# A change to a kernel

A Trainium2 kernel in Tile for eight cores. Each change is traced through the code before it is run; then its result is given, and at the end why.

## The inputs

From the reference program:

~~~python
kernel_name = 'mk_conv_attn_hybrid_d2_conv_nchw512_r2_9337fd'
~~~

The reference program's inputs, by name, type and shape, before any split over the cores:

~~~text
x: bfloat16 [4, 256, 32, 32]
L0_conv_gn_weight: bfloat16 [256]
L0_conv_gn_bias: bfloat16 [256]
L0_conv_qkv_w: bfloat16 [768, 256]
L0_conv_qkv_b: bfloat16 [768]
L0_conv_out_w: bfloat16 [256, 256]
L0_conv_out_b: bfloat16 [256]
L1_attn_qW1: bfloat16 [256, 256]
L1_attn_qW2: bfloat16 [256, 256]
L1_attn_kW1: bfloat16 [256, 256]
L1_attn_kW2: bfloat16 [256, 256]
L1_attn_vW1: bfloat16 [256, 256]
L1_attn_vW2: bfloat16 [256, 256]
L1_attn_aWq: bfloat16 [256, 256]
L1_attn_aWk: bfloat16 [256, 256]
L1_attn_aWv: bfloat16 [256, 256]
L1_attn_Wout: bfloat16 [256, 256]
L1_ffn_gate_w: bfloat16 [256, 8]
L1_ffn_w1: bfloat16 [8, 256, 1024]
L1_ffn_b1: bfloat16 [8, 1024]
L1_ffn_w2: bfloat16 [8, 1024, 256]
L1_ffn_b2: bfloat16 [8, 256]
L1_ffn_ln_g: bfloat16 [256]
L1_ffn_ln_b: bfloat16 [256]
~~~

## The kernel

This version passes the check below. Parts that the changes do not touch are left out, as marked.

~~~python
from contextlib import ExitStack
import numpy as np
import concourse.bass as bass
import concourse.tile as tile
from concourse import mybir
from concourse.replica_groups import get_cc_xor_peer_info, get_hbm_peer
BF = mybir.dt.bfloat16
FH = mybir.dt.float16
F32 = mybir.dt.float32
AF = mybir.ActivationFunctionType
OP = mybir.AluOpType
AX = mybir.AxisListType
PE_ENG = mybir.EngineType.PE
POOL = mybir.EngineType.Pool
ACT_ENG = mybir.EngineType.Activation
DVE_ENG = mybir.EngineType.DVE
SP_ENG = mybir.EngineType.SP
def input_shard_spec():
    return {"x": (("core_a", "core_b"), None, None, None)}
def kernel(tc, ins, outs):
    nc = tc.nc
    out = outs[0]
# ... lines 23 to 27 left out
    ):
# ... lines 29 to 33 left out
        ph = ph_stack.enter_context(tc.sbuf_pool(name="phase1", bufs=1))
        every = cp.tile([128, 2, 2, 8, 256], BF, name="every")
        q2_own = cp.tile([128, 2, 512], FH, name="q2_own")
        q2_peer = cp.tile([128, 2, 512], FH, name="q2_peer")
        op_own = cp.tile([128, 4, 256], FH, name="op_own")
        op_peer = cp.tile([128, 4, 256], FH, name="op_peer")
        ALL = {PE_ENG, ACT_ENG, DVE_ENG, POOL}
        ch = lambda a: slice(a * 128, (a + 1) * 128)
        x_sb = ph.tile([128, 2, 1024], BF, name="x_sb")
# ... lines 43 to 47 left out
        ca = np.concatenate([np.eye(128, dtype=np.float16), gm, np.tile(np.arange(8, dtype=np.float16), (128, 1)), np.stack([np.broadcast_to(np.arange(4), (128, 4)), np.broadcast_to(np.arange(1, 129)[:, None], (128, 4))], 2).reshape(128, 8).astype(np.float16), np.repeat(np.array([[128, 0], [1, 0], [0, 1], [0, 1]] + [[0, 0]] * 124, np.float16), 1, 1)], 1)
        ca_d = nc.inline_tensor(ca, name="ca_d")
        consta = cp.tile([128, 274], FH, name="consta")
        nc.sync.dma_start(out=consta[:], in_=ca_d[:, :])
        id_h = consta[:, 0:128]
        vec = cp.tile([128, 128], BF, name="vec")
        nc.vector.memset(vec[:], 0.0)
        vecb = cp.tile([128, 128], BF, name="vecb")
        nc.vector.memset(vecb[:], 0.0)
        dz = cp.tile([128, 512], BF, name="dz")
# ... lines 58 to 65 left out
        qkvw = ph.tile([128, 6, 256], BF, name="qkvw")
# ... lines 67 to 69 left out
        wo = ph.tile([128, 2, 256], BF, name="wo")
        mat = lambda k: ins[k][:, :].rearrange("(a p) c -> p a c", p=128)
        nc.sync.dma_start(out=wo[:], in_=mat("L0_conv_out_w"))
        x_own = ph.tile([128, 2, 512], BF, name="x_own")
        for z in range(2):
            nc.sync.dma_start(out=x_own[:, :, z * 256:(z + 1) * 256], in_=xv[:, :, bass.ds(half * 256 + z * 512, 256)])
        W = {}
        for k in ["aWq", "aWk", "qW2", "aWv", "Wout", "vW2", "qW1", "kW1", "vW1", "kW2"]:
            W[k] = ph.tile([128, 2, 256], BF, name="w_" + k)
            nc.sync.dma_start(out=W[k][:], in_=mat("L1_attn_" + k))
        gate = cp.tile([128, 2, 8], BF, name="gate")
        nc.sync.dma_start(out=gate[:], in_=mat("L1_ffn_gate_w"))
        cb = np.concatenate([np.triu(np.ones((128, 128), np.float16)), np.tile(np.arange(1, 1025, dtype=np.float16), (128, 1))], 1)
        cb_d = nc.inline_tensor(cb, name="cb_d")
        constb = cp.tile([128, 1152], FH, name="constb")
# ... lines 85 to 87 left out
        tri = constb[:, 0:128]
        iota = constb[:, 128:1152]
        w1 = cp.tile([128, 8, 2, 1024], BF, name="w1")
        w2 = cp.tile([128, 8, 8, 256], BF, name="w2")
        def load_w(e, k):
            if k == 0:
                nc.sync.dma_start(out=w1[:, e], in_=ins["L1_ffn_w1"][e].rearrange("(a p) f -> p a f", p=128))
            else:
                nc.sync.dma_start(out=w2[:, e], in_=ins["L1_ffn_w2"][e].rearrange("(a p) f -> p a f", p=128))
# ... lines 97 to 101 left out
        one_h = cp.tile([128, 128], FH, name="one_h")
        nc.gpsimd.memset(one_h[:], 1.0)
        nh4 = cp.tile([128, 2, 2], F32, name="nh4")
        nc.gpsimd.memset(nh4[:], -0.5)
        nhalf = cp.tile([128, 2], F32, name="nhalf")
# ... lines 107 to 112 left out
        def to_peer(dst, src, sem):
            for arm in tc.SwitchCoreId([POOL]):
                pi = get_hbm_peer(arm.pa)
                cc.remote_dma(dst, src, remote_sem=cc.sems[sem], pid=pi.peer_pid, routing_id=pi.peer_routing_id, dma_engine_mask=pi.peer_dma_mask)
        def evict(eng, o, i):
            if eng == "v":
                nc.vector.tensor_copy(out=o, in_=i)
            else:
                nc.scalar.copy(out=o, in_=i)
        def warm(n, cols=512):
            p = pss.tile([128, 512], F32, name="warm", tag="s")
            for _ in range(n):
                nc.tensor.matmul(p[:, 0:cols], dz[:, 0:128], dz[:, 0:cols], start=True, stop=True)
        def transpose_mat(src, name, eng="v", big=False):
            dst = ph.tile([128, 2, 256], BF, name=name)
            p = (psb if big else pss).tile([128, 2, 256], BF, name="tp", tag="b" if big else "s")
            for a in range(2):
                for b in range(2):
                    nc.tensor.transpose(p[:, b, ch(a)], src[:, a, ch(b)], id_b[:])
            evict(eng, dst[:], p[:])
            return dst
        def mm256(lhs, rhs, name, eng="a", dt=FH, big=False):
            dst = ph.tile([128, 2, 256], dt, name=name)
            p = (psb if big else pss).tile([128, 2, 256], F32, name="mp", tag="b" if big else "s")
            for a in range(2):
                for k in range(2):
                    nc.tensor.matmul(p[:, a, :], lhs(k, a), rhs(k), start=(k == 0), stop=(k == 1))
            evict(eng, dst[:], p[:])
            return dst
        man = ExitStack()
        man.enter_context(tc.manual_schedule(engines=ALL))
        warm(8)
        mv = cp.tile([128, 2, 2], F32, name="mv")
        bst = cp.tile([128, 2, 6], F32, name="bst")
        dz1 = cp.tile([128, 1], F32, name="dz1")
        nc.vector.memset(dz1[:], 0.0)
        junk = ph.tile([128, 1024], FH, name="junk")
        s2 = cp.tile([128, 2], F32, name="s2")
        nc.scalar.activation(dz1[:], dz1[:], AF.Exp)
        nc.scalar.activation(junk[:, 0:512], x_sb[:, 1, 0:512], AF.Identity, accum_out=s2[:, 0:1])
        nc.scalar.activation(junk[:, 0:512], x_sb[:, 1, 0:512], AF.Square, accum_out=s2[:, 1:2])
        mw = cp.tile([128, 2], F32, name="mw")
        bsw = cp.tile([128, 6], F32, name="bsw")
        id_b = cp.tile([128, 128], BF, name="id_b")
        grp = cp.tile([128, 128], F32, name="grp")
        e_iota = cp.tile([128, 8], F32, name="e_iota")
        for h in range(2):
            nc.vector.bn_stats(out=bst[:, h, :], in_=x_sb[:, 0, h * 512:(h + 1) * 512])
        nc.vector.bn_aggr(out=mv[:, 0, :], in_=bst[:].rearrange("p a b -> p (a b)"))
        nc.vector.bn_stats(out=bsw[:], in_=x_sb[:, 1, 512:1024])
        nc.vector.scalar_tensor_tensor(out=mv[:, 0, 1:2], in0=mv[:, 0, 0:1], scalar=mv[:, 0, 0:1], in1=mv[:, 0, 1:2], op0=OP.mult, op1=OP.add)
        nc.vector.bn_aggr(out=mw[:], in_=bsw[:])
        nc.vector.tensor_scalar(out=mv[:, 1, :], in0=s2[:], scalar1=1.0 / 1024, scalar2=None, op0=OP.mult)
# ... lines 166 to 170 left out
        cmat = cp.tile([4, 2], BF, name="cmat")
        nc.gpsimd.tensor_copy(out=cmat[:], in_=consta[0:4, 272:274])
        info_f = cp.tile([128, 256], BF, name="info")
# ... lines 174 to 176 left out
        vT = cp.tile([128, 16], F32, name="vT")
        vTb = cp.tile([128, 16], BF, name="vTb")
        gp = pss.tile([128, 2, 2], F32, name="gp", tag="s")
        nc.tensor.matmul(gp[:].rearrange("p a b -> p (a b)"), grp[:], mv[:].rearrange("p a b -> p (a b)"), start=True, stop=True)
        vp = pss.tile([128, 128], BF, name="vp", tag="s")
        nc.tensor.transpose(vp[:], vec[:], id_b[:])
        M = mm256(lambda k, a: qkvw[:, k, ch(a)], lambda k: qkvw[:, 2 + k, :], "M", "a")
        warm(3)
        gs = cp.tile([128, 2, 2], F32, name="gs")
        gv = cp.tile([128, 2], F32, name="gv")
# ... lines 187 to 192 left out
        wkb_p = pss.tile([128, 2], F32, name="wkb_p", tag="s")
# ... lines 194 to 196 left out
        wkb = cp.tile([128, 2], F32, name="wkb")
        nc.scalar.mul(wkb[:], wkb_p[:], 0.0625)
        gsc = cp.tile([128, 2], F32, name="gsc")
        gbi = cp.tile([128, 2], F32, name="gbi")
# ... lines 201 to 203 left out
        xo = ph.tile([128, 2, 512], FH, name="xo")
        def norm(c, sl):
            nc.vector.tensor_scalar(out=xo[:, c, sl], in0=x_own[:, c, sl], scalar1=gsc[:, c:c + 1], scalar2=gbi[:, c:c + 1], op0=OP.mult, op1=OP.subtract)
        qs = cp.tile([128, 2], F32, name="qs")
        qb = cp.tile([128, 2], F32, name="qb")
        gbh = cp.tile([128, 2], FH, name="gbh")
# ... lines 210 to 215 left out
        qm = ph.tile([128, 2, 512], FH, name="qm")
        def qm_mm(h):
            sl = slice(h * 256, (h + 1) * 256)
            for a in range(2):
                p = pss.tile([128, 256], F32, name="qp", tag="s")
                for k in range(2):
                    nc.tensor.matmul(p[:], M[:, k, ch(a)], xo[:, k, sl], start=(k == 0), stop=(k == 1))
                if a:
                    nc.vector.tensor_scalar(out=qm[:, a, sl], in0=p[:], scalar1=qs[:, a:a + 1], scalar2=qb[:, a:a + 1], op0=OP.mult, op1=OP.add)
                else:
                    nc.scalar.activation(qm[:, a, sl], p[:], AF.Identity, bias=qb[:, a:a + 1], scale=qs[:, a:a + 1])
        nc.vector.tensor_scalar(out=gbh[:], in0=gbi[:], scalar1=-1.0, scalar2=None, op0=OP.mult)
        qm_mm(0)
        WVO = mm256(lambda k, a: qkvw[:, 4 + k, ch(a)], lambda k: woT[:, k, :], "WVO", "a")
        for c in range(2):
            norm(c, slice(256, 512))
        WVOs = ph.tile([128, 2, 256], FH, name="WVOs")
# ... lines 233 to 235 left out
        V = ph.tile([128, 8, 256], FH, name="V")
        def Vmm(j, eng):
            p = pss.tile([128, 2, 256], F32, name="vpp", tag="s")
            for i in range(2):
                for k in range(2):
                    nc.tensor.matmul(p[:, i, :], x_sb[:, k, ch(2 * j + i)], WVOs[:, k, :], start=(k == 0), stop=(k == 1))
            evict(eng, V[:, 2 * j:2 * j + 2, :], p[:])
        xob = ph.tile([128, 2, 512], FH, name="xob")
        xTh = ph.tile([128, 4, 256], FH, name="xTh")
        obc = cp.tile([128, 2], F32, name="obc")
        def ob_mm():
            p = pss.tile([128, 2], F32, name="ob_p", tag="s")
            for a in range(2):
                for k in range(2):
                    nc.tensor.matmul(p[:, a:a + 1], woT[:, k, ch(a)], vTb[:, 8 + k:9 + k], start=(k == 0), stop=False)
                for k in range(2):
                    nc.tensor.matmul(p[:, a:a + 1], WVO[:, k, ch(a)], gbh[:, k:k + 1], start=False, stop=(k == 1))
            nc.vector.tensor_tensor(out=obc[:], in0=p[:], in1=vT[:, 10:12], op=OP.add)
            for c in range(2):
                nc.gpsimd.tensor_scalar(out=xob[:, c, :], in0=xo[:, c, :], scalar1=obc[:, c:c + 1], scalar2=None, op0=OP.add)
        def xT_mm():
            p = pss.tile([128, 4, 256], FH, name="xtp", tag="s")
            for i in range(4):
                for c in range(2):
                    nc.tensor.transpose(p[:, i, ch(c)], xob[:, c, ch(i)], id_h[:])
            nc.scalar.copy(out=xTh[:], in_=p[:])
        t = ph.tile([128, 4, 256], F32, name="t")
        tH = ph.tile([128, 4, 256], FH, name="tH")
        Ps, Zs, PTs, ms = {}, {}, {}, {}
        def S(i):
            sp = psb.tile([128, 1024], F32, name="sp", tag="b")
            for k in range(2):
                for h in range(2):
                    nc.tensor.matmul(sp[:, h * 512:(h + 1) * 512], qm[:, k, ch(i)], x_sb[:, k, h * 512:(h + 1) * 512], start=(k == 0), stop=(k == 1))
            nm = wk.tile([128, 1], F32, name="nm")
            nc.vector.tensor_reduce(out=nm[:], in_=sp[:], axis=AX.X, op=OP.max, negate=True)
            Ps[i] = (sp, nm)
        def E(i):
            sp, nm = Ps[i]
            P = ph.tile([128, 1024], FH, name="P", bufs=3)
            Z = wk.tile([128, 1], F32, name="Z", bufs=4)
            nc.scalar.activation(P[:], sp[:], AF.Exp, bias=nm[:], accum_out=Z[:])
            Ps[i], Zs[i] = P, Z
        def T(i):
            ps = [pss.tile([128, 4, 128], FH, name="ptp", tag="s") for _ in range(2)]
            PT = ph.tile([128, 8, 128], FH, name="PT", bufs=2)
            for j in range(8):
                nc.tensor.transpose(ps[j // 4][:, j % 4, :], Ps[i][:, ch(j)], id_h[:])
            nc.vector.tensor_copy(out=PT[:, 0:4], in_=ps[0][:])
            nc.scalar.copy(out=PT[:, 4:8], in_=ps[1][:])
            PTs[i] = PT
        def O(i):
            op = pss.tile([128, 256], F32, name="op", tag="s")
            for j in range(8):
                nc.tensor.matmul(op[:], PTs[i][:, j, :], V[:, j, :], start=(j == 0), stop=(j == 7))
            rz = wk.tile([128, 1], F32, name="rz")
            nc.vector.reciprocal(out=rz[:], in_=Zs[i][:])
            nc.vector.scalar_tensor_tensor(out=t[:, i, :], in0=op[:], scalar=rz[:], in1=xTh[:, i, :], op0=OP.mult, op1=OP.add)
            s6 = wk.tile([128, 6], F32, name="s6a")
            m2 = wk.tile([128, 2], F32, name="m2a", bufs=4)
            nc.vector.bn_stats(out=s6[:], in_=t[:, i, :])
            nc.vector.bn_aggr(out=m2[:], in_=s6[:])
            r = wk.tile([128, 1], F32, name="ra", bufs=4)
# ... lines 299 to 301 left out
        xl = ph.tile([128, 2, 512], FH, name="xl")
        xts = {}
        def L(i):
            m2, r = ms[i]
            xt = wk.tile([128, 256], FH, name="xt")
            nc.vector.tensor_scalar(out=xt[:], in0=t[:, i, :], scalar1=m2[:, 0:1], scalar2=r[:], op0=OP.subtract, op1=OP.mult)
            xts[i] = xt
            nc.gpsimd.tensor_copy(out=tH[:, i, :], in_=t[:, i, :])
        def X(i):
            xp = pss.tile([128, 2, 128], FH, name="xp", tag="s")
            for c in range(2):
                nc.tensor.transpose(xp[:, c, :], xts[i][:, ch(c)], id_h[:])
            nc.scalar.copy(out=xl[:, :, ch(i)], in_=xp[:])
        W1h = {}
        def halve():
            for k in ("qW1", "kW1", "vW1"):
                W1h[k] = ph.tile([128, 2, 256], BF, name="h_" + k)
                nc.gpsimd.tensor_scalar(out=W1h[k][:], in0=W[k][:], scalar1=0.5, scalar2=None, op0=OP.mult)
# ... lines 320 to 335 left out
        R = mm256(lambda k, a: aqT[:, k, ch(a)], lambda k: akT[:, k, :], "R")
# ... lines 337 to 346 left out
        QR = mm256(lambda k, a: q2T[:, k, ch(a)], lambda k: R[:, k, :], "QR", big=True)
        AO = mm256(lambda k, a: avT[:, k, ch(a)], lambda k: W["Wout"][:, k, :], "AO", big=True)
# ... lines 349 to 353 left out
        vbp = psb.tile([128, 128], BF, name="vbp", tag="b")
        nc.tensor.transpose(vbp[:], vecb[:], id_b[:])
        vTB = cp.tile([128, 128], F32, name="vTB")
        nc.scalar.copy(out=vTB[:], in_=vbp[:])
        gatef = cp.tile([128, 2, 8], FH, name="gatef")
        for c in range(2):
            nc.gpsimd.tensor_scalar(out=gatef[:, c, :], in0=gate[:, c, :], scalar1=vTB[:, 10 + c:11 + c], scalar2=None, op0=OP.mult)
        bb = cp.tile([128, 2, 128], BF, name="bb")
# ... lines 362 to 365 left out
        hs = {k: ph.tile([128, 2, 512], FH, name="hh_" + k) for k in ("qW1", "kW1", "vW1")}
        silus = {}
        def silu_mm(k, h, big=False):
            sl = slice(h * 256, (h + 1) * 256)
            p = (psb if big else pss).tile([128, 2, 256], F32, name="hp", tag="b" if big else "s")
            for a in range(2):
                for c in range(2):
                    nc.tensor.matmul(p[:, a, :], W1h[k][:, c, ch(a)], xl[:, c, sl], start=(c == 0), stop=(c == 1))
            th = ph.tile([128, 2, 256], F32, name="th", bufs=4)
            nc.scalar.activation(th[:], p[:], AF.Tanh)
            silus[k, h] = (th, p)
        def silu_out(k, h):
            th, p = silus[k, h]
            nc.vector.scalar_tensor_tensor(out=hs[k][:, :, h * 256:(h + 1) * 256], in0=th[:], scalar=1.0, in1=p[:], op0=OP.add, op1=OP.mult)
        qps = {}
        def q_mm(h, a):
            sl = slice(h * 256, (h + 1) * 256)
            if a == 0:
                qps[h] = psb.tile([128, 2, 256], F32, name="qqp", tag="b")
            n = 0
            for src, wt in ((xl, R), (hs["qW1"], QR)):
                for k in range(2):
                    nc.tensor.matmul(qps[h][:, a, :], wt[:, k, ch(a)], src[:, k, sl], start=(n == 0), stop=(n == 3))
                    n += 1
            if a:
                nc.scalar.copy(out=q2_own[:, :, sl], in_=qps[h][:])
        k_own = ph.tile([128, 2, 512], FH, name="k_own")
        v_own = ph.tile([128, 4, 256], FH, name="v_own")
        def k_mm(h):
            sl = slice(h * 256, (h + 1) * 256)
            p = pss.tile([128, 2, 256], F32, name="kp", tag="s")
            for a in range(2):
                for k in range(2):
                    nc.tensor.matmul(p[:, a, :], W["kW2"][:, k, ch(a)], hs["kW1"][:, k, sl], start=(k == 0), stop=(k == 1))
            nc.vector.tensor_tensor(out=k_own[:, :, sl], in0=p[:], in1=xl[:, :, sl], op=OP.add)
        def v_mm(h, eng):
            p = ps2.tile([128, 2, 256], F32, name="vv", tag="o", bufs=2)
            for q in range(2):
                n = 0
                for src, wt in ((xl, AO), (hs["vW1"], VAO)):
                    for k in range(2):
                        nc.tensor.matmul(p[:, q, :], src[:, k, ch(2 * h + q)], wt[:, k, :], start=(n == 0), stop=(n == 3))
                        n += 1
            evict(eng, v_own[:, 2 * h:2 * h + 2, :], p[:])
        silu_mm("qW1", 0)
        silu_mm("kW1", 0)
        VAO = mm256(lambda k, a: v2T[:, k, ch(a)], lambda k: AO[:, k, :], "VAO", big=True)
# ... lines 413 to 436 left out
        gc_p = pss.tile([128, 8], F32, name="gc_p", tag="s")
        for k in range(2):
            nc.tensor.matmul(gc_p[:], bb[:, k, :], gate[:, k, :], start=(k == 0), stop=(k == 1))
        gc = cp.tile([128, 8], F32, name="gc")
        nc.scalar.copy(out=gc[:], in_=gc_p[:])
        gn_p = pss.tile([128, 8], F32, name="gn_p", tag="s")
        for k in range(2):
            nc.tensor.matmul(gn_p[:], one_h[:], gatef[:, k, :], start=(k == 0), stop=(k == 1))
        gn_sum = cp.tile([128, 8], F32, name="gn_sum")
        nc.scalar.mul(gn_sum[:], gn_p[:], -1.0 / 256)
        gatec = cp.tile([128, 2, 8], FH, name="gatec")
        nc.gpsimd.tensor_tensor(out=gatec[:], in0=gatef[:], in1=gn_sum[:].rearrange("p (o e) -> p o e", o=1).to_broadcast([128, 2, 8]), op=OP.add)
        ps_stack.close()
        ps2 = ps_stack.enter_context(tc.psum_pool(name="ps2", bufs=4, reuse_waits="tile"))
        P1 = ph.tile([128, 4, 1024], FH, name="P1")
        vs = ph.tile([128, 4, 256], FH, name="vs")
        sps = {}
        def s1_own(j):
            sps[j] = ps2.tile([128, 1024], F32, name="sp1", tag="b", bufs=3)
            for k in range(2):
                nc.tensor.matmul(sps[j][:, 0:512], k_own[:, k, ch(j)], q2_own[:, k, :], start=(k == 0), stop=(k == 1))
        def s1_peer_mm(j):
            for k in range(2):
                nc.tensor.matmul(sps[j][:, 512:1024], k_own[:, k, ch(j)], q2_peer[:, k, :], start=(k == 0), stop=(k == 1))
        def s1_exp(j):
            p = sps[j]
            nm = wk.tile([128, 1], F32, name="nm1")
            nc.vector.tensor_reduce(out=nm[:], in_=p[:], axis=AX.X, op=OP.max, negate=True)
            Z = wk.tile([128, 1], F32, name="Z1", bufs=4)
            nc.scalar.activation(P1[:, j, :], p[:], AF.Exp, bias=nm[:], accum_out=Z[:])
            return Z
        def vscale(j, Z):
            nc.vector.tensor_scalar(out=vs[:, j, :], in0=v_own[:, j, :], scalar1=Z[:], scalar2=None, op0=OP.mult)
        def zrec(Z):
            nc.vector.reciprocal(out=Z[:], in_=Z[:])
        og = {}
        def oj(w, j, blocks=range(4)):
            for i in blocks:
                if j == 0 and i % 2 == 0:
                    og[w, i // 2] = ps2.tile([128, 2, 256], F32, name="og%d" % w, tag="bo"[w], bufs=(3, 2)[w])
                q = 512 * (1 - w) + i * 128
                nc.tensor.matmul(og[w, i // 2][:, i % 2, :], P1[:, j, q:q + 128], vs[:, j, :], start=(j == 0 and i % 2 == 0), stop=(w == 0 and j == 3), skip_group_check=True)
# ... lines 479 to 503 left out
        for i in range(2):
            h = slice(2 * i, 2 * i + 2)
            evict("av"[i], op_own[:, h, :], og[0, i][:])
            to_peer(op_peer[:, h, :], op_own[:, h, :], 1 + i)
        def tadd(pr):
            for i in range(2):
                nc.tensor.matmul(og[1, pr][:, i, :], id_h[:], tH[:, 2 * pr + i, :], start=False, stop=False, skip_group_check=True)
# ... lines 511 to 515 left out
        un = cp.tile([128, 4, 256], FH, name="un")
        th2 = cp.tile([128, 4, 256], FH, name="th2")
        s6b = cp.tile([128, 4, 6], F32, name="s6b")
        m2b = cp.tile([128, 4, 2], F32, name="m2b")
        rb = cp.tile([128, 4, 2], F32, name="rb")
        res = cp.tile([128, 4, 256], FH, name="res")
        l = cp.tile([128, 4, 8], F32, name="l")
        m8 = cp.tile([128, 4, 8], F32, name="m8")
        mi = cp.tile([128, 4, 8], mybir.dt.uint32, name="mi")
        eq = cp.tile([128, 4, 2, 8], FH, name="eq")
        sel = cp.tile([128, 4, 8], FH, name="sel")
        lp = {}
        def ID(pr):
            for i in (2 * pr, 2 * pr + 1):
                nc.tensor.matmul(og[1, pr][:, i % 2, :], id_h[:], op_peer[:, i, :], start=False, stop=True, skip_group_check=True)
        def A(pr):
            cs = (2 * pr, 2 * pr + 1)
            ps = slice(2 * pr, 2 * pr + 2)
            for i in cs:
                nc.scalar.copy(out=th2[:, i, :], in_=og[1, pr][:, i % 2, :])
            for i in cs:
                nc.vector.bn_stats(out=s6b[:, i, :], in_=th2[:, i, :])
            for i in cs:
                nc.vector.bn_aggr(out=m2b[:, i, :], in_=s6b[:, i, :])
            nc.vector.tensor_scalar(out=rb[:, ps, 0], in0=m2b[:, ps, 1], scalar1=1.0 + 1e-5, scalar2=1e-10, op0=OP.mult, op1=OP.add)
            nc.gpsimd.tensor_tensor(out=rb[:, ps, 0], in0=rb[:, ps, 0], in1=nhalf[:], op=OP.pow)
        xu = cp.tile([128, 4, 2, 128], FH, name="xu")
        def U(pr):
            xp = ps2.tile([128, 2, 2, 128], FH, name="xp2", tag="b", bufs=3)
            for q in range(2):
                for c in range(2):
                    nc.tensor.transpose(xp[:, q, c, :], th2[:, 2 * pr + q, ch(c)], id_h[:])
            nc.scalar.copy(out=xu[:, 2 * pr:2 * pr + 2], in_=xp[:])
        def G(pr):
            lp[pr] = ps2.tile([128, 2, 8], F32, name="lp", tag="b", bufs=3)
            for q in range(2):
                for k in range(2):
                    nc.tensor.matmul(lp[pr][:, q, :], xu[:, 2 * pr + q, k, :], gatec[:, k, :], start=(k == 0), stop=(k == 1))
        def N(pr):
            ps = slice(2 * pr, 2 * pr + 2)
            nc.vector.scalar_tensor_tensor(out=nb[:, ps], in0=m2b[:, ps, 0], scalar=-1.0, in1=rb[:, ps, 0], op0=OP.mult, op1=OP.mult)
            for i in (2 * pr, 2 * pr + 1):
                nc.scalar.activation(un[:, i, :], th2[:, i, :], AF.Identity, scale=rb[:, i, 0:1], bias=nb[:, i:i + 1])
        nb = cp.tile([128, 4], F32, name="nb")
        ex = cp.tile([128, 4, 8], F32, name="ex")
        ew = cp.tile([128, 2, 4], F32, name="ew")
        b48 = lambda ap: ap.to_broadcast([128, 4, 8])
        def gate_w1():
            nc.vector.tensor_tensor(out=ex[:], in0=l[:], in1=b48(m8[:, :, 0:1]), op=OP.subtract)
            nc.vector.tensor_tensor(out=ew[:, 1, :], in0=m8[:, :, 1], in1=m8[:, :, 0], op=OP.subtract)
            nc.scalar.activation(ex[:], ex[:], AF.Exp)
            nc.scalar.activation(ew[:, 1, :], ew[:, 1, :], AF.Exp)
            nc.scalar.activation(dz1[:], dz1[:], AF.Gelu)
        def RT(pr):
            cs = (2 * pr, 2 * pr + 1)
            ps = slice(2 * pr, 2 * pr + 2)
            nc.vector.tensor_tensor(out=l[:, ps, :], in0=lp[pr][:], in1=rb[:, ps, 0:1].to_broadcast([128, 2, 8]), op=OP.mult)
            nc.vector.tensor_tensor(out=l[:, ps, :], in0=l[:, ps, :], in1=gc[:].rearrange("p (o e) -> p o e", o=1).to_broadcast([128, 2, 8]), op=OP.add)
            for i in cs:
                nc.vector.max(out=m8[:, i, :], in_=l[:, i, :])
            for i in cs:
                nc.vector.max_index(out=mi[:, i, :], in_max=m8[:, i, :], in_values=l[:, i, :])
            for k in range(2):
                nc.vector.tensor_tensor(out=eq[:, ps, k, :], in0=e_iota[:].rearrange("p (o e) -> p o e", o=1).to_broadcast([128, 2, 8]), in1=mi[:, ps, k:k + 1].to_broadcast([128, 2, 8]), op=OP.is_equal)
            nc.vector.tensor_tensor(out=sel[:, ps, :], in0=eq[:, ps, 0, :], in1=eq[:, ps, 1, :], op=OP.add)
        cc.wait_inc(cc.sems[1], 16, acquire=[op_peer[:, 0:2, :]])
        ID(0)
# ... lines 583 to 592 left out
        RT(0)
        N(0)
        N(1)
        RT(1)
        gate_w1()
        wm = ps2.tile([128, 512], F32, name="wm", tag="b", bufs=3)
        for _ in range(4):
            nc.tensor.matmul(wm[:], dz[:, 0:128], dz[:], start=True, stop=True)
        ps_stack.close()
        psf = ps_stack.enter_context(tc.psum_pool(name="psf", bufs=2, reuse_waits="tile"))
        ph_stack.close()
        ffn = ph_stack.enter_context(tc.sbuf_pool(name="ffn", bufs=1, reuse_waits="tile"))
        rkp = psf.tile([128, 4, 8], F32, name="rkp", tag="fin", bufs=1)
        ybuf = [ffn.tile([128, 1536], BF, name="ybuf%d" % c) for c in range(2)]
        ytmps = []
        for b in range(2):
            yt = [ffn.tile([128, 512], BF, name="ytmp%d%d" % (b, c)) for c in range(2)]
            for c in range(2):
                nc.gpsimd.memset(yt[c][:], 0.0)
            ytmps.append(yt)
        cntp = psf.tile([128, 8], F32, name="cntp", tag="y")
        for j in range(4):
            nc.tensor.matmul(cntp[:], one_h[:], sel[:, j, :], start=(j == 0), stop=(j == 3))
        for i in range(4):
            for j in range(i + 1):
                nc.tensor.matmul(rkp[:, i, :], tri[:] if j == i else one_h[:], sel[:, j, :], start=(j == 0), stop=(j == i))
        cnt_i = cp.tile([1, 8], mybir.dt.int32, name="cnt_i")
        cnt_f = cp.tile([128, 8], F32, name="cnt_f")
        nc.vector.tensor_scalar(out=cnt_i[:], in0=cntp[0:1, :], scalar1=1.0, scalar2=None, op0=OP.max)
        nc.vector.tensor_copy(out=cnt_f[:], in_=cntp[:])
        rk = cp.tile([128, 4, 8], F32, name="rk")
        nc.vector.tensor_tensor(out=rk[:], in0=rkp[:], in1=sel[:], op=OP.mult)
        Pes, xss, hs2, xps = {}, {}, {}, {}
        Pes[0] = ffn.tile([128, 4, 512], BF, name="Pe", bufs=4)
        for i in range(4):
            nc.vector.tensor_scalar(out=Pes[0][:, i, :], in0=iota[:, 0:512], scalar1=rk[:, i, 0:1], scalar2=None, op0=OP.is_equal)
# ... lines 629 to 632 left out
        )
        for k, en in (("dve", nc.vector), ("pe", nc.tensor), ("act", nc.scalar)):
            for g in range(2):
                rs = [en.shape_register(4 * g + q) for q in range(4)]
# ... lines 637 to 639 left out
        wh = cp.tile([128, 2, 4], F32, name="wh")
        gsl = cp.tile([128, 4, 8], F32, name="gsl")
        gtm = cp.tile([128, 2, 4, 8], F32, name="gtm")
        Zg = cp.tile([128, 4], F32, name="Zg")
        m1 = cp.tile([128, 4], F32, name="m1")
        nc.gpsimd.memset(m1[:], -1.0)
        def gate_w2():
            nc.gpsimd.memset(ew[:, 0, :], 1.0)
            w = 4
            while w:
                nc.gpsimd.tensor_tensor(out=ex[:, :, 0:w], in0=ex[:, :, 0:w], in1=ex[:, :, w:2 * w], op=OP.add)
                w //= 2
            nc.gpsimd.tensor_tensor(out=Zg[:], in0=ex[:, :, 0], in1=m1[:], op=OP.pow)
            nc.gpsimd.tensor_tensor(out=wh[:], in0=ew[:], in1=Zg[:].rearrange("p (o i) -> p o i", o=1).to_broadcast([128, 2, 4]), op=OP.mult)
            for k in range(2):
                nc.gpsimd.tensor_tensor(out=gtm[:, k], in0=eq[:, :, k, :], in1=wh[:, k, :].rearrange("p (i o) -> p i o", o=1).to_broadcast([128, 4, 8]), op=OP.mult)
            nc.gpsimd.tensor_tensor(out=gsl[:], in0=gtm[:, 0], in1=gtm[:, 1], op=OP.add)
            nc.gpsimd.tensor_copy(out=info[:, :, :, 2], in_=gsl[:])
            nc.gpsimd.tensor_tensor(out=info[:, :, :, 3], in0=gsl[:], in1=info[:, :, :, 2], op=OP.subtract)
        st = cp.tile([128, 8], F32, name="st")
        st2 = cp.tile([128, 8], F32, name="st2")
        st_i = cp.tile([1, 8], mybir.dt.int32, name="st_i")
        svs = []
        def starts():
            nc.vector.memset(st[:, 0:1], 0.0)
            nc.vector.tensor_copy(out=st[:, 1:8], in_=cnt_f[:, 0:7])
            for d, x0, x1 in ((1, st, st2), (2, st2, st), (4, st, st2)):
                nc.vector.tensor_copy(out=x1[:, 0:d], in_=x0[:, 0:d])
                nc.vector.tensor_tensor(out=x1[:, d:8], in0=x0[:, d:8], in1=x0[:, 0:8 - d], op=OP.add)
            nc.vector.tensor_copy(out=st_i[:], in_=st2[0:1, :])
            _, sv = nc.values_load_multi_w_load_instructions(
                st_i[:], engines=(POOL, DVE_ENG, ACT_ENG), min_val=0, max_val=1024,
                skip_runtime_bounds_check_because="the experts' slots are 1024 in all",
            )
            svs.extend(sv)
        def onehot(e):
            dve = reg["dve", e]
            Pe = ffn.tile([128, 4, 512], BF, name="Pe", bufs=4)
            for i in range(4):
                nc.vector.tensor_scalar(out=Pe[:, i, :].shape_from_register(dve), in0=iota[:, 0:512].shape_from_register(dve), scalar1=rk[:, i, e:e + 1], scalar2=None, op0=OP.is_equal)
            Pes[e] = Pe
        def dispatch(e, tag="x", cs=(0, 1)):
            pe = reg["pe", e]
            for c in cs:
                xsp = psf.tile([128, 512], F32, name="xsp", tag=tag)
                for i in range(4):
                    nc.tensor.matmul(xsp[:].shape_from_register(pe), un[:, i, ch(c)], Pes[e][:, i, :].shape_from_register(pe), start=(i == 0), stop=(i == 3))
                xps[e, c] = xsp
        def xs_evict(e, engs="vv", cs=(0, 1)):
            if 0 in cs:
                xss[e] = ffn.tile([128, 2, 512], BF, name="xs", bufs=3)
            xs = xss[e]
            for c in cs:
                r = reg[{"v": "dve", "a": "act"}[engs[c]], e]
                o, i = xs[:, c, :].shape_from_register(r), xps[e, c][:].shape_from_register(r)
                if engs[c] == "v":
                    nc.vector.tensor_scalar(out=o, in0=i, scalar1=vTB[:, 10 + c:11 + c], scalar2=vTB[:, 12 + c:13 + c], op0=OP.mult, op1=OP.add)
                else:
                    nc.scalar.activation(o, i, AF.Identity, scale=vTB[:, 10 + c:11 + c], bias=vTB[:, 12 + c:13 + c])
        def up(e, f):
            pe, act = reg["pe", e], reg["act", e]
            if f == 0:
                hs2[e] = ffn.tile([128, 8, 512], BF, name="h", bufs=2)
            p = psf.tile([128, 512], F32, name="hpp", tag="h", bufs=3)
            for k in range(2):
                nc.tensor.matmul(p[:].shape_from_register(pe), w1[:, e, k, ch(f)], xss[e][:, k, :].shape_from_register(pe), start=(k == 0), stop=(k == 1))
            nc.scalar.activation(hs2[e][:, f, :].shape_from_register(act), p[:].shape_from_register(act), AF.Gelu, bias=vTB[:, 32 + e * 8 + f:33 + e * 8 + f])
        yps = {}
        def down(e, c, f):
            pe = reg["pe", e]
            if f == 0:
                yps[e, c] = psf.tile([128, 512], F32, name="yp", tag="y")
                if e == 7:
                    nc.tensor.matmul(yps[e, c][:], dz[:, 0:128], dz[:], start=True, stop=False, skip_group_check=True)
            nc.tensor.matmul(yps[e, c][:].shape_from_register(pe), w2[:, e, f, ch(c)], hs2[e][:, f, :].shape_from_register(pe), start=(f == 0 and e < 7), stop=(f == 7), skip_group_check=e == 7)
        def y_out(e, c):
            b2 = vTB[:, 16 + 2 * e + c:17 + 2 * e + c]
            if e == 7:
                o = ybuf[c][:, bass.ds(svs[e], 512)]
                if c:
                    nc.scalar.activation(o, yps[e, c][:], AF.Identity, bias=b2)
                else:
                    nc.vector.tensor_scalar(out=o, in0=yps[e, c][:], scalar1=b2, scalar2=None, op0=OP.add)
                return
            dve = reg["dve", e]
            nc.vector.tensor_scalar(out=ytmps[e % 2][c][:].shape_from_register(dve), in0=yps[e, c][:].shape_from_register(dve), scalar1=b2, scalar2=None, op0=OP.add)
            nc.gpsimd.tensor_copy(out=ybuf[c][:, bass.ds(svs[e], 512)], in_=ytmps[e % 2][c][:])
        PT = ffn.tile([128, 8, 512], FH, name="PTs")
        inf = ffn.tile([4, 1536], BF, name="inf")
        itmps = []
        for b in range(2):
            it = ffn.tile([4, 512], BF, name="itmp%d" % b)
            nc.gpsimd.memset(it[:], 0.0)
            itmps.append(it)
        sc = cp.tile([128, 8, 2], F32, name="sc")
        def slot_info(e):
            pe, act = reg["pe", e], reg["act", e]
            p = psf.tile([128, 512], F32, name="ip", tag="fin", bufs=1)
            for i in range(4):
                nc.tensor.matmul(p[:].shape_from_register(pe), info_f[:, i * 32 + e * 4:i * 32 + e * 4 + 128], Pes[e][:, i, :].shape_from_register(pe), start=(i == 0), stop=(i == 3))
            nc.scalar.activation(itmps[e % 2][:].shape_from_register(act), p[0:4, :].shape_from_register(act), AF.Identity)
            nc.gpsimd.tensor_copy(out=inf[:, bass.ds(svs[e], 512)], in_=itmps[e % 2][:])
        def slot_cols():
            p = psf.tile([128, 8, 2], F32, name="scp", tag="fin", bufs=1)
            for b in range(8):
                nc.tensor.matmul(p[:, b, :], inf[:, ch(b)], cmat[:], start=True, stop=True)
            nc.vector.tensor_copy(out=sc[:], in_=p[:])
        def slot_mat(b):
            nc.vector.tensor_scalar(out=PT[:, b, :], in0=iota[:, 0:512], scalar1=sc[:, b, 0:1], scalar2=sc[:, b, 1:2], op0=OP.is_equal, op1=OP.mult)
        rr = cp.tile([128, 4, 2], F32, name="rr")
        def residual_scale():
            nc.vector.tensor_scalar(out=rb[:, :, 1], in0=m2b[:, :, 1], scalar1=1e-5, scalar2=None, op0=OP.add)
            nc.gpsimd.tensor_tensor(out=rb[:, :, 1], in0=rb[:, :, 1], in1=nh4[:].rearrange("p a b -> p (a b)"), op=OP.pow)
            nc.gpsimd.tensor_tensor(out=rr[:, :, 0], in0=m2b[:, :, 0], in1=rb[:, :, 1], op=OP.mult)
            nc.gpsimd.tensor_scalar(out=rr[:, :, 0], in0=rr[:, :, 0], scalar1=-1.0, scalar2=None, op0=OP.mult)
            nc.gpsimd.tensor_scalar(out=rr[:, :, 1], in0=rb[:, :, 1], scalar1=1.0, scalar2=None, op0=OP.add)
        def residual(i):
            nc.vector.tensor_scalar(out=res[:, i, :], in0=th2[:, i, :], scalar1=rr[:, i, 1:2], scalar2=rr[:, i, 0:1], op0=OP.mult, op1=OP.add)
        gate_w2()
        dispatch(0)
        onehot(1)
        dispatch(1, "y")
        xs_evict(0, "av")
        xs_evict(1, "vv")
        onehot(2)
        for f in range(8):
            up(0, f)
        starts()
        for f in range(2):
            up(1, f)
        dispatch(2, cs=(0,))
        up(1, 2)
        dispatch(2, cs=(1,))
        xs_evict(2)
        onehot(3)
# ... lines 775 to 800 left out
        ysl = ffn.tile([128, 2, 8, 128], BF, name="ysl")
        def y_T(c, b, eng):
            p = psf.tile([128, 4, 128], BF, name="ytp", tag="h", bufs=3)
            for q in range(4):
                nc.tensor.transpose(p[:, q, :], ybuf[c][:, ch(4 * b + q)], id_b[:])
            evict(eng, ysl[:, c, 4 * b:4 * b + 4, :], p[:])
        fin = {}
        def fin_res(c, h):
            fin[c, h] = psf.tile([128, 256], F32, name="fin", tag=("fin", "x", "x", "y")[2 * c + h], bufs=(1, 2, 2, 2)[2 * c + h])
            for i in range(2):
                nc.tensor.matmul(fin[c, h][:, ch(i)], res[:, 2 * h + i, ch(c)], id_h[:], start=(i == 0), stop=False, skip_group_check=True)
        def fin_mm(c, h, b0=0, b1=8):
            for b in range(b0, b1):
                nc.tensor.matmul(fin[c, h][:], ysl[:, c, b, :], PT[:, b, h * 256:(h + 1) * 256], start=False, stop=(b == 7), skip_group_check=True)
        ov = out[:, :, :, :].rearrange("b (c p) h w -> p b c (h w)", p=128)
        def near(arm, q):
            return get_cc_xor_peer_info(arm.logical - arm.logical % 8 + q, q, node_id_4=arm.node_id_4).peer_dma_mask.bit_count() == 16
        def emit(c, h):
            evict("vava"[2 * c + h], every[:, c, h, 0, :], fin[c, h][:])
            for arm in tc.SwitchCoreId([POOL]):
                r = arm.logical % 8
                if r:
                    pi = get_cc_xor_peer_info(arm.logical, r, node_id_4=arm.node_id_4)
                    sem = cc.sems[3 + 4 * near(arm, r) + 2 * c + h]
                    cc.remote_dma(every[:, c, h, r, :], every[:, c, h, 0, :], remote_sem=sem, pid=pi.peer_pid, routing_id=pi.peer_routing_id, dma_engine_mask=pi.peer_dma_mask)
                else:
                    for k in (1, 0):
                        qs = [q for q in range(1, 8) if near(arm, q) == bool(k)]
                        n = sum(get_cc_xor_peer_info(arm.logical + q, q, node_id_4=arm.node_id_4).peer_dma_mask.bit_count() for q in qs)
                        cc.wait_inc(cc.sems[3 + 4 * k + 2 * c + h], n, acquire=[every[:, c, h, q, :] for q in qs])
# ... lines 831 to 854 left out
        fin_mm(0, 1, 0, 4)
        y_T(0, 1, "v")
        for f in range(4):
            down(7, 1, f)
        fin_mm(0, 0, 4, 8)
        emit(0, 0)
        for f in range(4, 8):
            down(7, 1, f)
        y_out(7, 1)
        y_T(1, 0, "v")
# ... lines 865 to 867 left out
        fin_mm(1, 0, 0, 4)
        y_T(1, 1, "v")
        fin_res(1, 1)
        fin_mm(1, 1, 0, 2)
# ... lines 872 to 892 left out
~~~

## The check

Each version is built for the chip and then run in the instruction-level simulator with its race detector on. The run must end, and the outputs must be finite and agree with the reference within bounds. A version can fail by a data race, a semaphore race, a deadlock, NaN or inf, wrong values, a read of memory that it has not written, or a refusal by the build. The simulator fills memory that was never written with NaN and refuses most reads of bytes that still belong to an earlier tile. Tile gives a tile its slot at its first write; tiles of one tag take their slots in the order in which the code first writes them, while other ready work may be reordered; a deadlock over slots is found when the kernel is built. The race detector takes semaphore waits and drains, with what follows from them, as order. Queue order serves between TensorE's matmuls and transposes, except in the row-tile case below; on another engine it does not order a compute instruction's write after an earlier compute instruction's read, whatever the distance. It also counts as data races, when nothing orders them, two engines on one PSUM bank and 32-partition quadrant, reads included; two matmuls from different row tiles of one tiling mode into one bank and quadrant; and two Pool instructions in which different Q7 cores both read or both write the same 16 partitions, the cores being counted from each operand's start partition. A wait on an engine's compute instruction covers its earlier compute instructions. Most reads of SBUF or PSUM bytes last written under another tensor's name are refused, padding included.

## Change 1, to the kernel above

~~~diff
--- before.py
+++ after.py
@@ -525,6 +525,15 @@
         eq = cp.tile([128, 4, 2, 8], FH, name="eq")
         sel = cp.tile([128, 4, 8], FH, name="sel")
         lp = {}
+        nb = cp.tile([128, 4], F32, name="nb")
+        ex = cp.tile([128, 4, 8], F32, name="ex")
+        eb = cp.tile([128, 4, 8], F32, name="eb")
+        m1 = cp.tile([128, 4], F32, name="m1")
+        rk = cp.tile([128, 4, 8], F32, name="rk")
+        ytmps, itmps = [], []
+        for b in range(2):
+            ytmps.append([cp.tile([128, 512], BF, name="ytmp%d%d" % (b, c)) for c in range(2)])
+            itmps.append(cp.tile([4, 512], BF, name="itmp%d" % b))
         def ID(pr):
             for i in (2 * pr, 2 * pr + 1):
                 nc.tensor.matmul(og[1, pr][:, i % 2, :], id_h[:], op_peer[:, i, :], start=False, stop=True, skip_group_check=True)
@@ -539,6 +548,8 @@
                 nc.vector.bn_aggr(out=m2b[:, i, :], in_=s6b[:, i, :])
             nc.vector.tensor_scalar(out=rb[:, ps, 0], in0=m2b[:, ps, 1], scalar1=1.0 + 1e-5, scalar2=1e-10, op0=OP.mult, op1=OP.add)
             nc.gpsimd.tensor_tensor(out=rb[:, ps, 0], in0=rb[:, ps, 0], in1=nhalf[:], op=OP.pow)
+            nc.gpsimd.tensor_scalar(out=nb[:, ps], in0=m2b[:, ps, 0], scalar1=-1.0, scalar2=None, op0=OP.mult)
+            nc.gpsimd.tensor_tensor(out=nb[:, ps], in0=nb[:, ps], in1=rb[:, ps, 0], op=OP.mult)
         xu = cp.tile([128, 4, 2, 128], FH, name="xu")
         def U(pr):
             xp = ps2.tile([128, 2, 2, 128], FH, name="xp2", tag="b", bufs=3)
@@ -552,32 +563,42 @@
                 for k in range(2):
                     nc.tensor.matmul(lp[pr][:, q, :], xu[:, 2 * pr + q, k, :], gatec[:, k, :], start=(k == 0), stop=(k == 1))
         def N(pr):
-            ps = slice(2 * pr, 2 * pr + 2)
-            nc.vector.scalar_tensor_tensor(out=nb[:, ps], in0=m2b[:, ps, 0], scalar=-1.0, in1=rb[:, ps, 0], op0=OP.mult, op1=OP.mult)
             for i in (2 * pr, 2 * pr + 1):
                 nc.scalar.activation(un[:, i, :], th2[:, i, :], AF.Identity, scale=rb[:, i, 0:1], bias=nb[:, i:i + 1])
-        nb = cp.tile([128, 4], F32, name="nb")
-        ex = cp.tile([128, 4, 8], F32, name="ex")
-        ew = cp.tile([128, 2, 4], F32, name="ew")
         b48 = lambda ap: ap.to_broadcast([128, 4, 8])
-        def gate_w1():
-            nc.vector.tensor_tensor(out=ex[:], in0=l[:], in1=b48(m8[:, :, 0:1]), op=OP.subtract)
-            nc.vector.tensor_tensor(out=ew[:, 1, :], in0=m8[:, :, 1], in1=m8[:, :, 0], op=OP.subtract)
-            nc.scalar.activation(ex[:], ex[:], AF.Exp)
-            nc.scalar.activation(ew[:, 1, :], ew[:, 1, :], AF.Exp)
-            nc.scalar.activation(dz1[:], dz1[:], AF.Gelu)
-        def RT(pr):
-            cs = (2 * pr, 2 * pr + 1)
+        def RT_l(pr, part):
             ps = slice(2 * pr, 2 * pr + 2)
-            nc.vector.tensor_tensor(out=l[:, ps, :], in0=lp[pr][:], in1=rb[:, ps, 0:1].to_broadcast([128, 2, 8]), op=OP.mult)
-            nc.vector.tensor_tensor(out=l[:, ps, :], in0=l[:, ps, :], in1=gc[:].rearrange("p (o e) -> p o e", o=1).to_broadcast([128, 2, 8]), op=OP.add)
-            for i in cs:
+            if part == 0:
+                nc.vector.tensor_tensor(out=l[:, ps, :], in0=lp[pr][:], in1=rb[:, ps, 0:1].to_broadcast([128, 2, 8]), op=OP.mult)
+            else:
+                nc.vector.tensor_tensor(out=l[:, ps, :], in0=l[:, ps, :], in1=gc[:].rearrange("p (o e) -> p o e", o=1).to_broadcast([128, 2, 8]), op=OP.add)
+        def RT_m(pr):
+            for i in (2 * pr, 2 * pr + 1):
                 nc.vector.max(out=m8[:, i, :], in_=l[:, i, :])
-            for i in cs:
+        def RT_i(pr):
+            for i in (2 * pr, 2 * pr + 1):
                 nc.vector.max_index(out=mi[:, i, :], in_max=m8[:, i, :], in_values=l[:, i, :])
-            for k in range(2):
-                nc.vector.tensor_tensor(out=eq[:, ps, k, :], in0=e_iota[:].rearrange("p (o e) -> p o e", o=1).to_broadcast([128, 2, 8]), in1=mi[:, ps, k:k + 1].to_broadcast([128, 2, 8]), op=OP.is_equal)
+        def RT_e(pr, k):
+            ps = slice(2 * pr, 2 * pr + 2)
+            nc.vector.tensor_tensor(out=eq[:, ps, k, :], in0=e_iota[:].rearrange("p (o e) -> p o e", o=1).to_broadcast([128, 2, 8]), in1=mi[:, ps, k:k + 1].to_broadcast([128, 2, 8]), op=OP.is_equal)
+        def RT_s(pr):
+            ps = slice(2 * pr, 2 * pr + 2)
             nc.vector.tensor_tensor(out=sel[:, ps, :], in0=eq[:, ps, 0, :], in1=eq[:, ps, 1, :], op=OP.add)
+        def rank(pool, tag, bufs, pr):
+            p = pool.tile([128, 2, 8], F32, name="rkp", tag=tag, bufs=bufs)
+            for i in (2 * pr, 2 * pr + 1):
+                for j in range(i + 1):
+                    nc.tensor.matmul(p[:, i % 2, :], tri[:] if j == i else one_h[:], sel[:, j, :], start=(j == 0), stop=(j == i))
+            return p
+        def rank_out(pr, p):
+            ps = slice(2 * pr, 2 * pr + 2)
+            nc.vector.tensor_tensor(out=rk[:, ps, :], in0=p[:], in1=sel[:, ps, :], op=OP.mult)
+        nc.scalar.activation(dz1[:], dz1[:], AF.Gelu)
+        nc.gpsimd.memset(eb[:], 2.718281828459045)
+        nc.gpsimd.memset(m1[:], -1.0)
+        for b in range(2):
+            for y in ytmps[b] + [itmps[b]]:
+                nc.gpsimd.memset(y[:], 0.0)
         cc.wait_inc(cc.sems[1], 16, acquire=[op_peer[:, 0:2, :]])
         ID(0)
         oj(1, 3, (2, 3))
@@ -590,11 +611,24 @@
         G(0)
         U(1)
         G(1)
-        RT(0)
         N(0)
         N(1)
-        RT(1)
-        gate_w1()
+        RT_l(0, 0)
+        RT_l(0, 1)
+        RT_m(0)
+        RT_i(0)
+        RT_l(1, 0)
+        RT_e(0, 0)
+        RT_l(1, 1)
+        RT_e(0, 1)
+        RT_m(1)
+        RT_s(0)
+        RT_i(1)
+        rka = rank(ps2, "b", 3, 0)
+        RT_e(1, 0)
+        RT_e(1, 1)
+        rank_out(0, rka)
+        RT_s(1)
         wm = ps2.tile([128, 512], F32, name="wm", tag="b", bufs=3)
         for _ in range(4):
             nc.tensor.matmul(wm[:], dz[:, 0:128], dz[:], start=True, stop=True)
@@ -602,30 +636,20 @@
         psf = ps_stack.enter_context(tc.psum_pool(name="psf", bufs=2, reuse_waits="tile"))
         ph_stack.close()
         ffn = ph_stack.enter_context(tc.sbuf_pool(name="ffn", bufs=1, reuse_waits="tile"))
-        rkp = psf.tile([128, 4, 8], F32, name="rkp", tag="fin", bufs=1)
         ybuf = [ffn.tile([128, 1536], BF, name="ybuf%d" % c) for c in range(2)]
-        ytmps = []
-        for b in range(2):
-            yt = [ffn.tile([128, 512], BF, name="ytmp%d%d" % (b, c)) for c in range(2)]
-            for c in range(2):
-                nc.gpsimd.memset(yt[c][:], 0.0)
-            ytmps.append(yt)
         cntp = psf.tile([128, 8], F32, name="cntp", tag="y")
         for j in range(4):
             nc.tensor.matmul(cntp[:], one_h[:], sel[:, j, :], start=(j == 0), stop=(j == 3))
-        for i in range(4):
-            for j in range(i + 1):
-                nc.tensor.matmul(rkp[:, i, :], tri[:] if j == i else one_h[:], sel[:, j, :], start=(j == 0), stop=(j == i))
+        rkb = rank(psf, "fin", 1, 1)
         cnt_i = cp.tile([1, 8], mybir.dt.int32, name="cnt_i")
         cnt_f = cp.tile([128, 8], F32, name="cnt_f")
         nc.vector.tensor_scalar(out=cnt_i[:], in0=cntp[0:1, :], scalar1=1.0, scalar2=None, op0=OP.max)
-        nc.vector.tensor_copy(out=cnt_f[:], in_=cntp[:])
-        rk = cp.tile([128, 4, 8], F32, name="rk")
-        nc.vector.tensor_tensor(out=rk[:], in0=rkp[:], in1=sel[:], op=OP.mult)
+        rank_out(1, rkb)
         Pes, xss, hs2, xps = {}, {}, {}, {}
         Pes[0] = ffn.tile([128, 4, 512], BF, name="Pe", bufs=4)
         for i in range(4):
-            nc.vector.tensor_scalar(out=Pes[0][:, i, :], in0=iota[:, 0:512], scalar1=rk[:, i, 0:1], scalar2=None, op0=OP.is_equal)
+            (nc.vector if i >= 2 else nc.gpsimd).tensor_scalar(out=Pes[0][:, i, :], in0=iota[:, 0:512], scalar1=rk[:, i, 0:1], scalar2=None, op0=OP.is_equal)
+        nc.vector.tensor_copy(out=cnt_f[:], in_=cntp[:])
         reg = {}
         _, counts = nc.values_load_multi_w_load_instructions(
             cnt_i[:], engines=(DVE_ENG, PE_ENG, ACT_ENG), min_val=1, max_val=512,
@@ -637,23 +661,18 @@
                 en.move_shape(rs, [[(1, counts[4 * g + q]), (1, 1), (1, 1), (1, 1)] for q in range(4)])
                 for q in range(4):
                     reg[k, 4 * g + q] = rs[q]
-        wh = cp.tile([128, 2, 4], F32, name="wh")
         gsl = cp.tile([128, 4, 8], F32, name="gsl")
-        gtm = cp.tile([128, 2, 4, 8], F32, name="gtm")
         Zg = cp.tile([128, 4], F32, name="Zg")
-        m1 = cp.tile([128, 4], F32, name="m1")
-        nc.gpsimd.memset(m1[:], -1.0)
         def gate_w2():
-            nc.gpsimd.memset(ew[:, 0, :], 1.0)
+            nc.gpsimd.tensor_tensor(out=ex[:], in0=l[:], in1=b48(m8[:, :, 0:1]), op=OP.subtract)
+            nc.gpsimd.tensor_tensor(out=ex[:], in0=eb[:], in1=ex[:], op=OP.pow)
+            nc.gpsimd.tensor_tensor(out=gsl[:], in0=ex[:], in1=sel[:], op=OP.mult)
             w = 4
             while w:
                 nc.gpsimd.tensor_tensor(out=ex[:, :, 0:w], in0=ex[:, :, 0:w], in1=ex[:, :, w:2 * w], op=OP.add)
                 w //= 2
             nc.gpsimd.tensor_tensor(out=Zg[:], in0=ex[:, :, 0], in1=m1[:], op=OP.pow)
-            nc.gpsimd.tensor_tensor(out=wh[:], in0=ew[:], in1=Zg[:].rearrange("p (o i) -> p o i", o=1).to_broadcast([128, 2, 4]), op=OP.mult)
-            for k in range(2):
-                nc.gpsimd.tensor_tensor(out=gtm[:, k], in0=eq[:, :, k, :], in1=wh[:, k, :].rearrange("p (i o) -> p i o", o=1).to_broadcast([128, 4, 8]), op=OP.mult)
-            nc.gpsimd.tensor_tensor(out=gsl[:], in0=gtm[:, 0], in1=gtm[:, 1], op=OP.add)
+            nc.gpsimd.tensor_tensor(out=gsl[:], in0=gsl[:], in1=b48(Zg[:].rearrange("p (i o) -> p i o", o=1)), op=OP.mult)
             nc.gpsimd.tensor_copy(out=info[:, :, :, 2], in_=gsl[:])
             nc.gpsimd.tensor_tensor(out=info[:, :, :, 3], in0=gsl[:], in1=info[:, :, :, 2], op=OP.subtract)
         st = cp.tile([128, 8], F32, name="st")
@@ -726,11 +745,6 @@
             nc.gpsimd.tensor_copy(out=ybuf[c][:, bass.ds(svs[e], 512)], in_=ytmps[e % 2][c][:])
         PT = ffn.tile([128, 8, 512], FH, name="PTs")
         inf = ffn.tile([4, 1536], BF, name="inf")
-        itmps = []
-        for b in range(2):
-            it = ffn.tile([4, 512], BF, name="itmp%d" % b)
-            nc.gpsimd.memset(it[:], 0.0)
-            itmps.append(it)
         sc = cp.tile([128, 8, 2], F32, name="sc")
         def slot_info(e):
             pe, act = reg["pe", e], reg["act", e]
@@ -759,7 +773,7 @@
         dispatch(0)
         onehot(1)
         dispatch(1, "y")
-        xs_evict(0, "av")
+        xs_evict(0, "aa")
         xs_evict(1, "vv")
         onehot(2)
         for f in range(8):
@@ -858,10 +872,10 @@
             down(7, 1, f)
         fin_mm(0, 0, 4, 8)
         emit(0, 0)
+        y_T(1, 0, "v")
         for f in range(4, 8):
             down(7, 1, f)
         y_out(7, 1)
-        y_T(1, 0, "v")
         fin_mm(0, 1, 4, 8)
         emit(0, 1)
         fin_res(1, 0)
~~~

### Trace

1. The diff, in order.
   - Hunk 1 creates `nb`, `ex`, `eb`, `m1`, `rk`, four `ytmp` and two `itmp` tiles in `cp`, before the phase ends.
   - Hunk 2: `A` computes `nb` on Pool.
   - Hunk 3: `N` loses its VectorE line, `gate_w1` and `ew` go, and `RT` is split. `rank` and `rank_out` appear, and the Gelu warm-up and Pool memsets move before the wait on `cc.sems[1]`.
   - Hunk 4 interleaves the routing steps and takes a `ps2` tag "b" slot for `rka`.
   - Hunk 5: `rkp` is halved, two of the four `Pes[0]` rows go to Pool, and the `cnt_f` copy moves later.
   - Hunk 6: `gate_w2` uses `pow` and `sel`; `wh` and `gtm` go.
   - Hunk 7 drops the `itmps` from `ffn`.
   - Hunk 8 makes `xs_evict(0, "aa")`.
   - Hunk 9 moves `y_T(1, 0, "v")` before `down(7, 1, 4..7)` and `y_out(7, 1)`.

2. `nb` on Pool. Pool's pow writes `rb[:, ps, 0]`, then `nb = -m2b`, then `nb *= rb`. All three operate on SBUF over all 128 partitions, so each core reads its own partitions. `N` then reads `nb[:, i:i + 1]` on ScalarE; Tile inserts that semaphore. The product equals the old one. Closed.

3. Does the split routing read anything early? For pr=0: `RT_l(0,0)` reads `lp[0]`, `RT_l(0,1)` adds `gc`, `RT_m(0)` writes `m8[:, 0:2]`, `RT_i(0)` writes `mi`, both `RT_e(0,k)` write `eq`, and `RT_s(0)` writes `sel[:, 0:2]`. `rank(ps2, "b", 3, 0)` uses i=0 with j=0, and i=1 with j=0,1, so only `sel[:, 0]` and `sel[:, 1]`. For pr=1 the same chain ends in `RT_s(1)` before `cntp` and `rkb`; i=2 uses j=0..2 and i=3 uses j=0..3. Every group closes before the next opens in the bank, so cleared written-bits do no harm. Closed.

4. Slots of `ps2` tag "b" (three). Calling the slot of the first `xp2` s0, the order is xp2, lp0, xp2, lp1, rka, wm, giving s0, s1, s2, s0, s1, s2. `rka` needs `lp[0]` released, which `RT_l(0,0)` does earlier on VectorE. `wm` needs the second `xp2` released, by its ScalarE copy. `rank_out(0, rka)` comes after the matmuls. No cycle. Exact places of `U(0)` and `G(0)` are partly left out, which does not alter this order.

5. `psf`: tag "y" has two slots. `cntp` takes one, and `dispatch(1, "y")` takes the other and then the first again. That second take needs the moved `cnt_f` copy, which stands on VectorE before the register loads and before `onehot(1)`. `rkb` in tag "fin" is read by `rank_out(1, rkb)` before `slot_info` needs the slot. Tags fin 1, x 2, y 2, h 3 total eight banks. Closed.

6. `Pes[0]` on Pool for i=0,1: inputs `iota` and `rk` are in SBUF and the output is SBUF, so no PSUM operand reaches Pool. `rk[:, 0:2]` is written by `rank_out(0)`, under `rk`. Closed.

7. `gate_w2`: `ex = l - m8[0]`, then e to that power with base `eb`, then `gsl = ex * sel`, before the in-place sums with w=4, 2, 1 destroy `ex`. `Zg = sum ** -1`. `sel` holds two ones, so `gsl` gets exp(0)/Z and exp(m8[1]-m8[0])/Z, as before. `Zg` broadcasts from [128,4,1] to [128,4,8]. Finite, since exponents are at most 0 and the sum at least 1.

8. `xs_evict(0, "aa")`: `reg["act", 0]` exists; Identity with per-partition scale and bias matches the VectorE form. The Gelu warm-up now precedes only Identity and copies. Closed.

9. Does `y_T(1, 0, "v")` read `ybuf[1]` columns 0..511 before expert 7 writes some? `y_out(7, 1)` writes from `svs[7]`. A token picks two different experts, so expert 7 has at most 512 of 1024 slots and `svs[7]` is at least 512. Its columns never meet 0..511. The column range was covered by expert 0's 512-wide write and later ones. Tag "h" order stays `y_T(0,1)`, `y_T(1,0)`, `y_T(1,1)`. Closed.

10. Space: `cp` stays open beside `ph`, so the moved tiles add to the peak of that phase. Growth: 4 × 1024 + 2 × 1024 + 128 (`eb`) − 32 (`ew`) − 32 (`wh`) − 256 (`gtm`) = 5952 bytes per partition. That is not small, so a sum follows.

11. `ph`, printed tiles and names: x_sb 4096, qkvw 3072, wo 1024, x_own 2048, ten W 10240, junk 2048, six transposes (woT, aqT, akT, avT, q2T, v2T) 6144, seven products (M, R, QR, AO, VAO, WVO, WVOs) 7168, xo 2048, qm 2048, V 4096, xob 2048, xTh 2048, t 4096, tH 2048, P 6144, PT 4096, xl 2048, W1h 3072, hs 6144, th 8192, k_own and v_own 4096, P1 8192, vs 2048. Total 98304.

12. `cp` before the change, padded to 32 bytes: every 16384, q2 and op pairs 8192, consta 576, vec and vecb 512, dz 1024, gate 32, constb 2304, w1 and w2 65536, one_h, id_b, grp, info, vTB and bb 2560, un, th2, res and xu 8192, about 2656 in small tiles. Total 107968. `wk` with one slot wherever no `bufs` is printed is about 1150.

13. Before: 98304 + 107968 + 1150 = 207422. After: 213374. The Trainium skill's SBUF page gives 224 KiB less 16 KiB of descriptor scratch, about 208 KiB or 212992 bytes. The new sum is over by some 382 bytes, with the left-out tiles and any further `wk` slots still to add. The old sum is under by 5570. Padding assumptions could move the figure by several hundred bytes, so the excess is likely rather than certain.

14. Ordering, slots and values close in steps 2 to 9. The one open place is the space of `cp` beside `ph`, met at build before anything runs. The forecast is a refusal for lack of space; if the limit is looser, the riskiest new access is the early `y_T(1, 0)`, closed by the bound on `svs[7]`.

Verdict before the run: the build refuses it (chance of passing: 45 in 100).

### Result

The version was refused by the build.

~~~text
ValueError: Not enough space for pool "phase1" with 96 kb per partition, max_allocated=0 in MemoryType.SB. There was 94.84375 kb per partition left
Pool allocated at kernel.py:41
~~~

## Trying a fix

Steps 10 to 13 found this. "phase1" needs step 11's 98304 bytes (96 kb); 94.84375 kb, or 97120, is left, so 1184 are missing. The two `itmp` tiles moved to `cp` cost 2048. They are first needed in `slot_info`; `ffn` can hold them.

~~~diff
--- before.py
+++ after.py
@@ -531,8 +531,7 @@
         m1 = cp.tile([128, 4], F32, name="m1")
         rk = cp.tile([128, 4, 8], F32, name="rk")
-        ytmps, itmps = [], []
+        ytmps = []
         for b in range(2):
             ytmps.append([cp.tile([128, 512], BF, name="ytmp%d%d" % (b, c)) for c in range(2)])
-            itmps.append(cp.tile([4, 512], BF, name="itmp%d" % b))
         def ID(pr):
             for i in (2 * pr, 2 * pr + 1):
@@ -598,5 +597,5 @@
         nc.gpsimd.memset(m1[:], -1.0)
         for b in range(2):
-            for y in ytmps[b] + [itmps[b]]:
+            for y in ytmps[b]:
                 nc.gpsimd.memset(y[:], 0.0)
         cc.wait_inc(cc.sems[1], 16, acquire=[op_peer[:, 0:2, :]])
@@ -746,4 +745,9 @@
         PT = ffn.tile([128, 8, 512], FH, name="PTs")
         inf = ffn.tile([4, 1536], BF, name="inf")
+        itmps = []
+        for b in range(2):
+            it = ffn.tile([4, 512], BF, name="itmp%d" % b)
+            nc.gpsimd.memset(it[:], 0.0)
+            itmps.append(it)
         sc = cp.tile([128, 8, 2], F32, name="sc")
         def slot_info(e):
~~~

`cp` shrinks by 2048 bytes, so 99168 are left for the 98304 of "phase1", 864 to spare. `ffn` holds `itmp0` and `itmp1` as before the change and no longer the four `ytmp` tiles, so it is 4096 smaller. The memsets still precede `slot_info`. What remains is a fault that the refusal hid, most likely in the new slot order of `rka` or the early `y_T(1, 0, "v")`; steps 4 and 9 close both. Chance of passing: 84 in 100.

The patched version passed the check.

The pass confirms that returning 2048 bytes from `cp` cures the overflow for the check; the patched version was not run on a chip. It gives up part of the change: the `itmp` memsets again stand after the phase, where `ffn` reuses its bytes, so they may again wait for the last use of the earlier tiles there. The printed lines use half of `junk`, but trimming that would free 1024 bytes, too few alone.

## Why change 1 failed

The rule is that pools open together must fit in one partition's SBUF, and that a tile on 4 partitions still reserves its bytes on all of them. The build's message applies it. Before the change, two things protected these lines: 4768 bytes to spare beside `ph`, and `ffn`, opened only after `ph_stack.close()`, as the home of the `ytmp` and `itmp` tiles. The limit is likely the about 208 KiB that the Trainium skill's SBUF page gives.

On a chip. The build refuses this version, so no program exists and nothing reaches a chip.

The trace in hindsight. The forecast was right. Steps 10 to 13 decided it: the growth of `cp`, and a `phase1` sum that the message matches exactly. Step 13 is off in "The old sum is under by 5570": 5952 less the 1184 missing is 4768. Its excess "some 382 bytes" is 802 short of 1184, as its words on unadded tiles allowed. Parts of steps 11 and 12 rested on left-out lines: the calls that make the six transposed tiles, and the `wk` figure. Step 4's order leans on the unprinted `U(0)`. The refusal settled the doubt of step 13 and tested nothing of steps 2 to 9; the patched version, which keeps the lines those steps treat, passed the check, which found no second fault there.

To carry over. When tiles move from a pool opened late into one that is open beside the largest phase pool, add up every pool open at that point in bytes per partition, counting a tile on few partitions at its full row size.
